# A change to a kernel

A Trainium2 kernel in raw Bass. Each change is traced through the code before it is run; then its result is given, and at the end why.

## The inputs

From the reference program:

~~~python
kernel_name = 'mk_macaron_d2_jaxref_r8_84f7f8'
~~~

The reference program's inputs, by name, type and shape:

~~~text
L0_attn_x: float32 [2, 1024, 128]
L0_attn_Wq: float32 [128, 128]
L0_attn_Wk: float32 [128, 128]
L0_attn_Wv: float32 [128, 128]
L0_attn_Wo: float32 [128, 128]
L0_attn_Wg: float32 [16, 128]
L0_attn_bg: float32 [16]
L0_ffn_Wr: float32 [128, 8]
L0_ffn_br: float32 [8]
L0_ffn_W1: float32 [8, 128, 128]
L0_ffn_b1: float32 [8, 128]
L0_ffn_W2: float32 [8, 128, 128]
L0_ffn_b2: float32 [8, 128]
L1_attn_Wq: float32 [128, 128]
L1_attn_bq: float32 [128]
L1_attn_Wk: float32 [128, 128]
L1_attn_bk: float32 [128]
L1_attn_Wv: float32 [128, 128]
L1_attn_bv: float32 [128]
L1_attn_gamma: float32 [128]
L1_attn_beta: float32 [128]
L1_ffn_Wr: float32 [128, 8]
L1_ffn_W1: float32 [8, 128, 512]
L1_ffn_b1: float32 [8, 512]
L1_ffn_W2: float32 [8, 512, 128]
L1_ffn_b2: float32 [8, 128]
~~~

## The kernel

This version passes the check below. Parts that the changes do not touch are left out, as marked.

~~~python
from contextlib import ExitStack
import concourse.bass as bass
from concourse import mybir
ALU = mybir.AluOpType
ACT = mybir.ActivationFunctionType
AX = mybir.AxisListType
F32 = mybir.dt.float32
BF16 = mybir.dt.bfloat16
U32 = mybir.dt.uint32
I32 = mybir.dt.int32
P = 128
B, S = 2, 1024
N = B * S
T = N // P
TB = S // P
E = 8
CAP = N // E
F1 = 512
FB = F1 // P
NT = T + E - 1
H, DH = 16, 8
EPS = 1e-5
QSCALE = DH ** -0.5
BIG = 65536.0
# ... lines 25 to 27 left out
NG = H // 4
GR = B * NG
# ... lines 30 to 37 left out
LEAD = 2
VD = 1
VG = 3
AEND = 12
# ... lines 42 to 54 stand in the diff
        ("a1_wq", P), ("a1_wk", P), ("a1_wv", P), ("a1_bv", P), ("a1_gamma", P), ("a1_beta", P),
    ):
        COLS[name] = (at, width)
        at += width
    return at
# ... lines 60 to 65 stand in the diff
def units_of(group):
    return [(4 * group + g, h) for h in range(2) for g in range(4)]
def tiles_of_unit(h):
    return range(HQ * h, HQ * (h + 1))
def attention_turns():
    turns, last = [], None
    for hh, h in [x for G in range(GR) for x in units_of(G)]:
        for n, i in enumerate(tiles_of_unit(h)):
# ... lines 74 to 80 left out
def attention_plan():
    turns = attention_turns()
    plan, at, held = [], 0, []
# ... lines 84 to 86 left out
    ahead = turns.index(("M", 3, 0)) + 1 + LEAD
    rest = len(turns) - ahead
    while at < ahead:
        plan.append(turns[at])
# ... lines 91 to 115 left out
def macaron_kernel(nc, x_in, params, f1_pack, f1_b2, out):
    with ExitStack() as ctx:
        def sb(name, shape, dt=F32):
            return ctx.enter_context(nc.sbuf_tensor(name, shape, dt))
        def sem(name):
            return ctx.enter_context(nc.semaphore(name))
        X = sb("X", [P, T, P])
        XN = sb("XN", [P, T, P + 1])
        XNT = sb("XNT", [P, N])
        C = sb("C", [P, NCOL])
        TRI = sb("TRI", [P, P], BF16)
        ONES = sb("ONES", [P, P], BF16)
# ... lines 128 to 135 left out
        LG = sb("LG", [P, T, E])
        LMAX = sb("LMAX", [P, T])
        EX = sb("EX", [P, T, E])
        SUM = sb("SUM", [P, T])
        GATE = sb("GATE", [P, T])
        HIT = sb("HIT", [P, T * E])
        NTH = sb("NTH", [P, T * E])
        MASK = sb("MASK", [P, E, T])
        MASKB = sb("MASKB", [P, E * T], BF16)
        INCL = sb("INCL", [P, E * T])
        POS = sb("POS", [P, E * T])
        PRD = sb("PRD", [P, E, T])
        SLOT = sb("SLOT", [P, T])
        PLACE = sb("PLACE", [P, T])
        KEPT = sb("KEPT", [P, T])
        SCAT = sb("SCAT", [P, T])
# ... lines 152 to 162 stand in the diff
        ARENA = sb("ARENA", [P, 32768])
        class Carve:
            def __init__(self):
                self.at = 0
            def __call__(self, *shape):
# ... lines 168 to 170 left out
                a = ARENA[:, self.at:self.at + size]
                self.at += size
                assert self.at <= 32768
                return a
            def bf(self, size):
                a = ARENA[:, self.at:self.at + size // 2].bitcast(BF16)
                self.at += size // 2
                assert self.at <= 32768
# ... lines 179 to 182 left out
        XG = m(T * P).rearrange("p (t d) -> p t d", t=T)
        YG = m(T * P).rearrange("p (t d) -> p t d", t=T)
        XS = m(NT * (P + 1)).rearrange("p (t d) -> p t d", t=NT)
        XST = m(NT * P)
        EO = m(NT * P).rearrange("p (t d) -> p t d", t=NT)
# ... lines 188 to 205 left out
        MD = m(NPT * P).rearrange("p (r n) -> p r n", r=NPT)
        ZT = m(2 * S).rearrange("p (r n) -> p r n", r=2)
        m.at = max(m.at, SPLIT + 7 * 512 + 2 * 3 * N // 2)
# ... lines 209 to 224 left out
        PS = ctx.enter_context(nc.psum_tensor("PS", [P, 8, 512], F32))
        sx = [nc.dram_tensor("slots_x", [T * P, P], F32, kind="Internal").ap()] * 2
        sx += [nc.dram_tensor(f"slots_x{k}", [NT * P, P + 1], F32, kind="Internal").ap() for k in (2, 3)]
# ... lines 228 to 231 left out
        def col(name, k=None, n=None):
            at, width = COLS[name]
            if k is None:
                return C[:, at:at + width]
            return C[:, at + k:at + k + n]
# ... lines 237 to 247 left out
        dve_step = sem("dve_step")
# ... lines 249 to 257 left out
        xt_copied = sem("xt_copied")
        logits_done = sem("logits_done")
        lg_ready = sem("lg_ready")
        ex_ready = sem("ex_ready")
        mask_ready = sem("mask_ready")
        counts_done = sem("counts_done")
        index_ready = sem("index_ready")
        gath_ready = sem("gath_ready")
        owner_ready = sem("owner_ready")
        xg_ready = sem("xg_ready")
        scattered = sem("scattered")
# ... lines 269 to 320 left out
        z_scaled = sem("z_scaled")
# ... lines 322 to 378 left out
        def _(sp):
            for a in range(0, T, 4):
                sp.dma_start(X[:, a:a + 4, :], x_rows[:, a:a + 4, :]).then_inc(x_loaded[a // 4], 16)
# ... lines 382 to 393 left out
            def moe(kind, k):
                sp.wait_ge(scattered, 16 * T * (k + 1))
                for c, (a, b) in enumerate(chunks_of(kind)):
                    width = P if kind == "ffn0" else P + 1
                    sp.dma_start(XS[:, a:b, 0:width], sx_rows[k][:, a:b, :]).then_inc(xs_loaded[c], 16)
                if kind == "ffn0":
                    for e in range(E):
                        sp.wait_ge(eo_copied, before(k, E, NT) + e + 1)
                        sp.dma_start(sy_rows[:, 2 * e:2 * e + 2, :], EO[:, 2 * e:2 * e + 2, :]).then_inc(eo_stored, 16)
                    return
                sp.wait_ge(y_scattered, 16 * NT * (k - 1))
                for c in range(T // 4):
                    sp.dma_start(YG[:, 4 * c:4 * c + 4, :], ty_rows[:, 4 * c:4 * c + 4, :]).then_inc(y_loaded[c], 16)
            def soft():
# ... lines 408 to 437 left out
                for r in range(3):
                    sp.dma_start(K3[MR + r:MR + r + 1, :, :, :].rearrange("o r g n -> o (r g n)"),
                                 ONES[0:Q3R * 4 * S // P, :]).then_inc(ones_loaded, 16)
# ... lines 441 to 447 left out
                for x in plan:
# ... lines 449 to 455 left out
                    if x[0] == "V" and x[1] % NS == NS - 1:
                        G = x[1] // NS
                        if G + Q3R < GR:
# ... lines 459 to 461 left out
            for kind, ln, k in STAGES:
                if kind in ("ffn0", "ffn1"):
                    moe(kind, k)
                elif kind == "lin":
# ... lines 466 to 468 left out
            for t in range(0, T, 4):
                sp.wait_ge(x_updated, T * 3 + t + 4)
                sp.dma_start(out_rows[:, t:t + 4, :], X[:, t:t + 4, :]).then_inc(out_stored, 16)
            sp.wait_ge(out_stored, 16 * T // 4)
# ... lines 473 to 482 stand in the diff
                    return i
                def gates(c):
                    pe.wait_ge(rest_loaded, 16)
# ... lines 486 to 516 stand in the diff
                    a, b = chunks[c]
                    pe.wait_ge(xs_loaded[c], 16 * (k + 1 if c < 4 else k - 1))
                    if c >= 2:
                        pe.wait_ge(xs_copied, nb + c - 1)
                    for t in range(a, b):
                        i = nc.tensor.transpose(PS[:, c % 2, (t - a) * P:(t - a + 1) * P], XS[:, t, 0:P], ident)
                    i.then_inc(xs_turned, 1)
                base = before(k, E, NT)
                if kind == "ffn0":
                    pe.wait_ge(ffn0_loaded, 16)
                    w1, w2 = col("f0_w1"), col("f0_w2")
                    def up(e):
# ... lines 529 to 531 left out
                        nc.tensor.matmul(PS[:, 4 + e % 2, 0:CAP], w1[:, e * P:(e + 1) * P],
                                         XST[:, e * CAP:(e + 1) * CAP], start=True, stop=True).then_inc(hid_done, 1)
# ... lines 534 to 553 left out
                pe.wait_ge(owner_ready, k - 1)
# ... lines 555 to 586 left out
            def linear(ln):
                pe.wait_ge(xt_copied, 4 * ln + 4)
# ... lines 589 to 649 left out
            def soft(ln):
                pe.wait_ge(xt_copied, 4 * ln + 4)
# ... lines 652 to 664 left out
                def wait_slot(n):
# ... lines 666 to 670 left out
                    else:
                        pe.wait_ge(z_scaled, 2 * k + i + 1)
# ... lines 673 to 684 left out
                for x in plan:
# ... lines 686 to 703 left out
                    elif kind == "M":
                        pe.wait_ge(m_split, maxima_number[k, i] + 1)
                        at, width = unit_columns(i)
                        o = PS[0:width, bank, 0:P // 2].bitcast(BF16)
                        nc.tensor.transpose(o, M3[:, k % 4, at:at + width], IDB[:, :]).then_inc(m_turned, 1)
                    elif kind == "T":
                        pe.wait_ge(z_copied, 4 * (k + 1))
                        for c in range(8 * i, 8 * i + 8):
                            src = ZT[:, :, :].rearrange("p a (r c) -> p c a r", c=16)[:, c]
# ... lines 713 to 726 left out
                    elif kind == "V":
# ... lines 728 to 734 left out
                        if diag is None:
# ... lines 736 to 741 left out
                        for lo, hi, what in parts:
                            if what == "masked":
                                pe.wait_ge(b_masked, masked_before(k + 1))
                            for g in range(4):
                                b, h = head_number(4 * G + g)
                                r = (4 * k + g) % NPT
                                v, width = V9[:, b * TB + j, h, :], 9
                                probs = PT[:, r, lo:hi]
                                if what == "denominator":
                                    v, width = ONE8, 32
                                elif what == "masked":
                                    v, width, probs = v[:, 0:DH], DH, MD[:, r, :]
                                ins = nc.tensor.matmul(PS[32 * g:32 * g + width, 7, lo:hi], v, probs,
                                                       start=(what == "denominator" and st in (0, TB)),
                                                       stop=(j == TB - 1), skip_group_check=True)
                        ins.then_inc(pv_done, 1)
# ... lines 758 to 764 stand in the diff
                    linear(ln)
                else:
                    soft(ln)
        @block.scalar
        def _(act):
# ... lines 770 to 782 left out
            def norm_turned(ln, after_soft):
                ahead = ln in (0, 2, 4)
                if ahead:
                    std(0)
                for c in range(T // 4):
                    if ahead and c + 1 < T // 4:
                        std(c + 1)
                    if ln == 2 and c == 0:
                        copy_y(1)
                    if after_soft and c == T // 4 - 1:
                        std(c)
                    if not ahead and (not after_soft or c == T // 4 - 1):
                        std(c)
# ... lines 796 to 803 stand in the diff
                    a, b = chunks[c]
                    act.wait_ge(xs_turned, nb + c + 1)
                    nc.scalar.copy(XST[:, a * P:b * P], PS[:, c % 2, 0:(b - a) * P]).then_inc(xs_copied, 1)
                copy_turned(0)
                copy_turned(1)
                base = before(k, E, NT)
                if kind == "ffn0":
                    for e in range(E):
# ... lines 812 to 816 left out
                        nc.scalar.activation(HG[:, e % 2, 0:CAP], PS[:, 4 + e % 2, 0:CAP], ACT.Relu,
                                             bias=col("f0_b1", e, 1)).then_inc(hid_active, 1)
                    return
                act.wait_ge(w_loaded, 16 * (E + 1))
                act.wait_ge(owner_ready, k - 1)
                def copy_w1(i):
                    owner = act.value_load(OWNERI[0:1, i:i + 1], min_val=0, max_val=E - 1)
                    if i >= 2:
                        act.wait_ge(hid_done, base + i - 1)
                    nc.scalar.copy(W1[:, i % 2, :], WT[:, bass.ds(owner * WB, F1)]).then_inc(w1_copied, 1)
                copy_w1(0)
                for i in range(NT):
# ... lines 829 to 832 left out
                    act.wait_ge(hid_biased, (k - 2) * NT + i + 1)
# ... lines 834 to 836 left out
            def linear():
                for c in range(4):
                    act.wait_ge(g_done, c + 1)
                    nc.scalar.activation(GT[:, c * 512:(c + 1) * 512], PS[:, 4 + c, :], ACT.Sigmoid,
                                         bias=col("a0_bg")).then_inc(g_ready, 1)
                for n in range(8):
# ... lines 843 to 852 left out
                    nc.scalar.activation(power, PS[:, bank, :], ACT.Exp, scale=scale).then_inc(exq_done, 1)
                copy_y(0)
            def soft():
                act.wait_ge(v9_ones, 1)
                nc.scalar.activation(BQS[:, :], col("a1_bq"), ACT.Copy, scale=S ** -0.5).then_inc(act_step, 1)
                act.wait_ge(act_step, 1)
                for n in range(8):
# ... lines 860 to 864 left out
                    nc.scalar.activation(QF[:, n % 4, :], PS[:, n % 4, :], ACT.Identity,
                                         bias=(BQS[:, :], col("a1_bk"))[w], scale=(S ** -0.5, 1.0)[w]).then_inc(qf_done, 1)
                    act.wait_ge(qf_done, n + 1)
                    nc.scalar.copy(PART[:, w, 0, four], QF[:, n % 4, :]).then_inc(part0_done, 1)
                for x in plan:
                    kind, k, i = x
                    if kind == "M":
# ... lines 872 to 875 left out
                        width = unit_columns(i)[1]
# ... lines 877 to 907 left out
        def _(dve):
            steps = [0]
            def link(ins):
                steps[0] += 1
                ins.then_inc(dve_step, 1)
                dve.wait_ge(dve_step, steps[0])
            stds = 0
            def stats(src, t):
                return nc.vector.bn_stats(STATS[:, t, :], src[:, t, :])
            def aggregated(c, last_stats):
                link(last_stats)
# ... lines 919 to 926 left out
            def inverse(c, number):
                dve.wait_ge(std_ready, number)
                r = RSTD[:, 4 * c:4 * c + 4]
                link(nc.vector.reciprocal(r, r))
            def norm(c, last_stats):
                inverse(c, variances(c, last_stats))
            def write_xn(c):
# ... lines 934 to 940 stand in the diff
                    for c in range(T // 4):
                        this = number
                        if c + 1 < T // 4:
                            number = variances(c + 1, before_norm(c + 1))
                        inverse(c, this)
                        write_xn(c)
                    return
# ... lines 948 to 953 stand in the diff
                nc.vector.tensor_copy(IDB[:, :], col("ident")).then_inc(consts_made, 1)
                nc.vector.memset(ONES[:, :], 1.0).then_inc(consts_made, 1)
                ids = col("ids")
                nc.vector.tensor_copy(FILL[:, P:P + 1].bitcast(U32), ids[:, T:T + 1]).then_inc(fill_made, 1)
                nc.vector.tensor_copy(XN[:, :, P:P + 1].rearrange("p t o -> p (t o)").bitcast(U32), ids[:, 0:T]
                                      ).then_inc(ids_made, 1)
            def after_load(c):
# ... lines 961 to 963 left out
                for t in range(4 * c, 4 * c + 4):
                    last = stats(X, t)
                return last
            def add_expert(k, t):
# ... lines 968 to 971 left out
                nc.vector.scalar_tensor_tensor(out=X[:, t, :], in0=YG[:, t, :], scalar=EFF[:, t:t + 1],
                                               in1=X[:, t, :], op0=ALU.mult, op1=ALU.add).then_inc(x_updated, 1)
# ... lines 974 to 1006 left out
            def after_soft(c):
                dve.wait_ge(z_scaled, GR)
# ... lines 1009 to 1012 left out
                return stats_of(X, c)
            def whole_chunks(piece):
                if piece == 0:
                    dve.wait_ge(z_scaled, GR // 2)
                if piece == 16:
                    dve.wait_ge(z_scaled, 3 * GR // 4)
# ... lines 1019 to 1026 left out
                elif 5 <= piece < 13 or 19 <= piece < 23:
                    c, part = divmod(piece - 5, 4) if piece < 13 else (2, piece - 19)
                    if part == 0:
                        scaled(c)
                    elif part == 1:
                        dve.wait_ge(first_roots, 1 if piece < 13 else 3)
                        attention_added(c)
                    elif part == 2:
                        aggregated(c, stats_of(X, c)).then_inc(first_vars, 1)
# ... lines 1036 to 1110 stand in the diff
                    dve.wait_ge(ffn0_loaded, 16)
                    for e in range(E):
                        dve.wait_ge(eo_done, base + e + 1)
                        nc.vector.tensor_tensor(
                            EO[:, 2 * e:2 * e + 2, :],
                            PS[:, 6 + e % 2, 0:2 * P].rearrange("p (s d) -> p s d", s=2),
                            col("f0_b2", e * P, P).unsqueeze(1).to_broadcast([P, 2, P]), ALU.add
                        ).then_inc(eo_copied, 1)
                else:
                    dve.wait_ge(w_loaded, 16 * (E + 1))
                    dve.wait_ge(owner_ready, k - 1)
                    owner = {}
                    def biased(i):
                        owner[i] = dve.value_load(OWNERI[0:1, i:i + 1], min_val=0, max_val=E - 1)
# ... lines 1125 to 1127 left out
                        b1 = WT[:, bass.ds(owner[i] * WB + F1 + FB * P, FB)].unsqueeze(2).to_broadcast([P, FB, P])
                        nc.vector.tensor_tensor(HB[:, i % 2, :].rearrange("p (f n) -> p f n", f=FB),
                                                PS[:, 4 + i % 2, :].rearrange("p (f n) -> p f n", f=FB), b1,
                                                ALU.add).then_inc(hid_biased, 1)
                    biased(0)
                    for i in range(NT):
                        if i + 1 < NT:
                            biased(i + 1)
                        dve.wait_ge(eo_done, base + i + 1)
                        nc.vector.tensor_tensor(EO[:, i, :], PS[:, 6 + i % 2, 0:P], B2[:, bass.ds(owner[i] * P, P)],
                                                ALU.add).then_inc(eo_copied, 1)
            def linear():
# ... lines 1140 to 1151 left out
                for n in range(B * DH):
# ... lines 1153 to 1162 left out
                    if n + 1 < B * DH:
                        nc.vector.tensor_tensor_scan(ST[:, n % 2, :], GT[:, b * S:(b + 1) * S], in_bank(n), 0.0,
                                                     ALU.mult, ALU.add).then_inc(state_done, 1)
                n, low, high = B * DH - 1, slice(0, 512), slice(512, S)
                gate, state = GT[:, S:2 * S], ST[:, n % 2, :]
                nc.vector.tensor_tensor_scan(state[:, low], gate[:, low], in_bank(n)[:, low], 0.0,
                                             ALU.mult, ALU.add).then_inc(state_done, 1)
                dve.wait_ge(state_done, n + 1)
                nc.vector.tensor_tensor_scan(state[:, high], gate[:, high], in_bank(n)[:, high], state[:, 511:512],
                                             ALU.mult, ALU.add).then_inc(state_done, 1)
# ... lines 1173 to 1175 left out
            def soft():
# ... lines 1177 to 1185 left out
                for c in range(4):
                    dve.wait_ge(vproj_done, c + 1)
                    nc.vector.tensor_tensor(
# ... lines 1189 to 1191 left out
                        ALU.add).then_inc(v9_ready, 1)
                z_steps = 0
                for x in plan:
                    kind, k, i = x
                    if kind == "A":
# ... lines 1197 to 1200 left out
                        nc.vector.tensor_reduce(NM[:, k % 4, i:i + 1],
                                                PS[:, slot:slot + 2, :].rearrange("p b n -> p (b n)"),
                                                AX.X, ALU.max, negate=True).then_inc(a_max, 1)
                    elif kind == "Z":
                        whole_chunks(k)
                    elif kind == "T":
# ... lines 1207 to 1211 left out
                        if 2 * k + i >= 1:
                            dve.wait_ge(z_scaled, 2 * k + i)
                        link(nc.vector.reciprocal(RD[:, :, :], ps[:, :, :, 8]))
                        nc.vector.tensor_tensor(zz, ps[:, :, :, 0:DH],
                                                RD[:, :, :].unsqueeze(3).to_broadcast([P, 8, 4, DH]),
# ... lines 1217 to 1223 stand in the diff
                        return after_moe(k, c)
                elif kind == "lin":
                    linear()
                    before_norm = after_linear
                else:
                    soft()
                    before_norm = after_soft
            for t in range(T):
                add_expert(3, t)
# ... lines 1233 to 1248 stand in the diff
                        pool.indirect_dma_start(ty, bass.IndirectOffsetOnAxis(ap=XS[:, i, P:P + 1].bitcast(U32), axis=0),
# ... lines 1250 to 1256 stand in the diff
                                            bass.IndirectOffsetOnAxis(ap=GATHI[:, t:t + 1], axis=0),
                                            bounds_check=slots - 1, oob_is_err=False).then_inc(gathered[t], 16)
            def linear():
                for n in range(B * DH):
# ... lines 1261 to 1266 left out
                    nc.gpsimd.tensor_tensor(QS[:, n % 8, 0:w], QT[:, b * S:b * S + w], ST[:, n % 2, 0:w], ALU.mult
                                            ).then_inc(qs_done, 1)
            def soft():
# ... lines 1270 to 1289 left out
                for c in range(T // 4):
                    four = X[:, 4 * c:4 * c + 4, :]
                    beta = col("a1_beta").unsqueeze(1).to_broadcast([P, 4, P])
                    nc.gpsimd.tensor_tensor(four, four, beta, ALU.add).then_inc(beta_added, 1)
                def inverse_roots(low, high, count):
                    pool.wait_ge(first_vars, count)
# ... lines 1296 to 1306 left out
                for x in plan:
# ... lines 1308 to 1310 left out
                    if kind == "S":
# ... lines 1312 to 1321 left out
                        nc.gpsimd.tensor_tensor(m2, rest, m1, ALU.subtract).then_inc(m_split, 1)
# ... lines 1323 to 1334 left out
            for kind, ln, k in STAGES:
                if kind in ("ffn0", "ffn1"):
                    moe(kind, k)
                elif kind == "lin":
# ... lines 1339 to 1341 left out
def kernel(**inputs):
    import numpy as np
    import concourse.bacc as _bacc
    from concourse.bass_utils import run_bass_kernel_spmd as _run
    g = {k: np.asarray(v) for k, v in inputs.items()}
    x = np.ascontiguousarray(g["L0_attn_x"].reshape(N, P))
    f = np.float32
    def rows(v):
        return np.broadcast_to(v.reshape(1, -1), (P, v.size))
    k, q = np.arange(P)[:, None], np.arange(P)[None, :]
    w1, w2 = g["L1_ffn_W1"], g["L1_ffn_W2"]
    part = {
        "ident": (k == q).astype(f), "tri": -(k > q).astype(f),
# ... lines 1355 to 1361 stand in the diff
        "a1_bq": g["L1_attn_bq"][:, None], "a1_bk": g["L1_attn_bk"][:, None],
        "f0_w1": g["L0_ffn_W1"].transpose(1, 0, 2).reshape(P, E * P),
        "f0_w2": g["L0_ffn_W2"].transpose(1, 0, 2).reshape(P, E * P),
        "f0_b2": rows(g["L0_ffn_b2"]),
        "a0_wq": g["L0_attn_Wq"].T, "a0_wk": g["L0_attn_Wk"].T,
        "a0_wg": np.repeat(g["L0_attn_Wg"].T, DH, axis=1),
        "a0_wv": np.repeat(g["L0_attn_Wv"].T.reshape(P, H, DH).transpose(0, 2, 1)[..., None], DH, axis=3).reshape(P, DH * P),
        "a0_wo": g["L0_attn_Wo"].T.reshape(H, 2, 4, P).transpose(2, 1, 0, 3).reshape(P, P),
        "hsum": (np.arange(32)[None, None, :] == 16 * np.arange(2)[None, :, None] + np.arange(P)[:, None, None] // DH
                 ).astype(f).reshape(P, 64),
        "a1_wq": g["L1_attn_Wq"].T, "a1_wk": g["L1_attn_Wk"].T, "a1_wv": g["L1_attn_Wv"].T,
        "a1_bv": rows(g["L1_attn_bv"]), "a1_gamma": rows(g["L1_attn_gamma"]), "a1_beta": rows(g["L1_attn_beta"]),
    }
    for name, (_, width) in COLS.items():
        assert part[name].shape == (P, width), (name, part[name].shape)
    params = np.ascontiguousarray(np.concatenate([part[name] for name in COLS], axis=1))
    pack = np.ascontiguousarray(np.concatenate([
        w1, w2.reshape(E, FB, P, P).transpose(0, 2, 1, 3).reshape(E, P, FB * P),
        g["L1_ffn_b1"].reshape(E, FB, P).transpose(0, 2, 1)], axis=2))
    b2 = np.ascontiguousarray(rows(g["L1_ffn_b2"]))
# ... lines 1382 to 1388 left out
~~~

## The check

Each version is built for the chip and then run in the instruction-level simulator with its race detector on. The run must end, and the outputs must be finite and agree with the reference within bounds. A version can fail by a data race, a semaphore race, a deadlock, NaN or inf, wrong values, a read of memory that it has not written, or a refusal by the build. The simulator fills memory that was never written with NaN and refuses most reads of bytes that still belong to an earlier tile. The race detector takes semaphore waits and drains, with what follows from them, as order. Queue order serves between TensorE's matmuls and transposes, except in the row-tile case below; on another engine it does not order a compute instruction's write after an earlier compute instruction's read, whatever the distance. It also counts as data races, when nothing orders them, two engines on one PSUM bank and 32-partition quadrant, reads included; two matmuls from different row tiles of one tiling mode into one bank and quadrant; and two Pool instructions in which different Q7 cores both read or both write the same 16 partitions, the cores being counted from each operand's start partition. A wait on an engine's compute instruction covers its earlier compute instructions. Most reads of SBUF or PSUM bytes last written under another tensor's name are refused, padding included.

## Change 1, to the kernel above

~~~diff
--- before.py
+++ after.py
@@ -42,13 +42,15 @@
 STEPS = [(0, j) for j in range(TB)] + [(1, j) for j in range(TB)]
 NS = len(STEPS)
 Z0 = 3
+HALVES = ((0, T // 2), (T // 2, T))
+PARTS = (HALVES, HALVES, HALVES, ((0, T),))
 ZSTEPS = [GR // 2 * NS + Z0 + n for n in range(16)] + [3 * GR // 4 * NS + Z0 + n for n in range(9)]
 ROOTS = {4: (0, 8, 2), 13: (0, 8, 4), 18: (8, 12, 5), 23: (8, 12, 6)}
 COLS = {}
 def _columns():
     at = 0
     for name, width in (
-        ("ident", P), ("tri", P), ("r8", P), ("r16", P), ("e256", P), ("jt", P), ("ti", NT * E), ("ids", T + 1),
+        ("ident", P), ("tri", P), ("r8", P), ("r16", P), ("e256", P), ("jt", P), ("ti", NT * 2 * E), ("ids", T + 1),
         ("f0_wr", E), ("f0_br", E), ("f0_b1", E), ("f1_wr", E), ("a0_bg", 1), ("a1_bq", 1), ("a1_bk", 1),
         ("f0_w1", E * P), ("f0_w2", E * P), ("f0_b2", E * P),
         ("a0_wq", P), ("a0_wk", P), ("a0_wg", P), ("a0_wv", DH * P), ("a0_wo", P), ("hsum", 2 * 32),
@@ -60,6 +62,8 @@
 NCOL = _columns()
 EARLY = COLS["f0_w1"][0]
 FFN0 = COLS["a0_wq"][0]
+def part_number(k, p):
+    return sum(len(x) for x in PARTS[:k]) + p + 1
 def head_of(group, g):
     u, ab = (group % NG) // 2, group % 2
     return 8 * u + 2 * g + ab
@@ -152,11 +156,18 @@
         GATH = sb("GATH", [P, T])
         EFF = sb("EFF", [P, T])
         CMP = sb("CMP", [P, E, T])
+        COUNT = sb("COUNT", [P, E])
         TILES = sb("TILES", [P, E])
-        ENDS = sb("ENDS", [P, E])
+        TILES2 = sb("TILES2", [P, E])
+        FRESH = sb("FRESH", [P, E])
+        ENDS = sb("ENDS", [P, 2 * E])
         BASE = sb("BASE", [P, E])
-        CMP2 = sb("CMP2", [P, NT, E])
+        SKIP = sb("SKIP", [P, E])
+        FULL = sb("FULL", [P, E])
+        FROM = sb("FROM", [P, E])
+        CMP2 = sb("CMP2", [P, NT, 2 * E])
         OWNER = sb("OWNER", [P, NT])
+        OVER = sb("OVER", [P, NT])
         OWNERI = sb("OWNERI", [P, NT], I32)
         SCATI = sb("SCATI", [P, T], U32)
         GATHI = sb("GATHI", [P, T], U32)
@@ -473,10 +484,12 @@
         @block.tensor
         def _(pe):
             ident = col("ident")
-            def norm_turned(ln, kind):
+            def norm_turned(ln, kind, k):
                 wr = col("f0_wr" if kind == "ffn0" else "f1_wr")
                 def logits(c):
                     pe.wait_ge(xt_copied, 4 * ln + c + 1)
+                    if k < 3 and c == 2:
+                        pe.wait_ge(lg_ready, part_number(k, 0))
                     for t in range(4 * c, 4 * c + 4):
                         i = nc.tensor.matmul(PS[:, 2, t * E:(t + 1) * E], XNT[:, t * P:(t + 1) * P], wr,
                                              start=True, stop=True)
@@ -486,31 +499,56 @@
                     pe.wait_ge(xt_copied, 4 * ln + c + 1)
                     nc.tensor.matmul(PS[:, 4 + c, :], col("a0_wg"), XNT[:, c * 512:(c + 1) * 512],
                                      start=True, stop=True).then_inc(g_done, 1)
-                if ln == 5:
-                    pe.wait_ge(z_scaled, GR)
-                for c in range(T // 4):
+                def turn(c):
                     pe.wait_ge(xn_ready, T * ln + 4 * c + 4)
                     if 4 * ln + c >= 2:
                         pe.wait_ge(xt_copied, 4 * ln + c - 1)
                     for t in range(4 * c, 4 * c + 4):
                         i = nc.tensor.transpose(PS[:, c % 2, (t % 4) * P:(t % 4 + 1) * P], XN[:, t, 0:P], ident)
                     i.then_inc(xt_turned, 1)
-                    if kind in ("ffn0", "ffn1") and c >= 1 and (ln < 5 or c == 1):
-                        logits(c - 1)
-                    if ln == 5 and c == T // 4 - 2:
-                        logits(c - 1)
-                        logits(c)
-                    if kind == "lin" and c >= 1:
-                        gates(c - 1)
-                if kind == "lin":
-                    gates(T // 4 - 1)
-                if kind in ("ffn0", "ffn1"):
-                    logits(T // 4 - 1).then_inc(logits_done, 1)
+                if ln == 5:
+                    pe.wait_ge(z_scaled, GR)
+                    turn(0)
+                    turn(1)
+                    logits(0)
+                    turn(2)
+                    logits(1)
+                    logits(2)
+                    turn(3)
+                    logits(3).then_inc(logits_done, 1)
+                    counts(k, 0)
+                elif kind in ("ffn0", "ffn1"):
+                    turn(0)
+                    turn(1)
+                    logits(0)
+                    logits(1).then_inc(logits_done, 1)
+                    turn(2)
+                    if kind == "ffn0":
+                        turn(3)
+                        logits(2)
+                        counts(k, 0)
+                    else:
+                        counts(k, 0)
+                        turn(3)
+                        logits(2)
+                    logits(3).then_inc(logits_done, 1)
+                    counts(k, 1)
+                else:
+                    for c in range(T // 4):
+                        turn(c)
+                        if kind == "lin" and c >= 1:
+                            gates(c - 1)
+                    if kind == "lin":
+                        gates(T // 4 - 1)
+            def counts(k, p):
+                a, b = PARTS[k][p]
+                mask = MASKB[:, a * E:b * E]
+                at, width = 2 * a * E, (b - a) * E
+                pe.wait_ge(mask_ready, part_number(k, p))
+                nc.tensor.matmul(PS[:, 3, at:at + width], TRI[:, :], mask, start=True, stop=True)
+                nc.tensor.matmul(PS[:, 3, at + width:at + 2 * width], ONES[:, :], mask, start=True,
+                                 stop=True).then_inc(counts_done, 1)
             def moe(kind, ln, k):
-                pe.wait_ge(mask_ready, k + 1)
-                nc.tensor.matmul(PS[:, 3, 0:P], TRI[:, :], MASKB[:, :], start=True, stop=True)
-                nc.tensor.matmul(PS[:, 3, P:2 * P], ONES[:, :], MASKB[:, :], start=True,
-                                 stop=True).then_inc(counts_done, 1)
                 chunks = chunks_of(kind)
                 nb = before(k, len(chunks_of("ffn0")), len(chunks_of("ffn1")))
                 def turn(c):
@@ -758,7 +796,7 @@
             pe.wait_ge(early_loaded, 16)
             pe.wait_ge(consts_made, 3)
             for kind, ln, k in STAGES:
-                norm_turned(ln, kind)
+                norm_turned(ln, kind, k)
                 if kind in ("ffn0", "ffn1"):
                     moe(kind, ln, k)
                 elif kind == "lin":
@@ -796,8 +834,13 @@
                     act.wait_ge(xt_turned, 4 * ln + c + 1)
                     nc.scalar.copy(XNT[:, c * 512:(c + 1) * 512], PS[:, c % 2, :]).then_inc(xt_copied, 1)
             def moe(kind, k):
-                act.wait_ge(lg_ready, k + 1)
-                nc.scalar.activation(EX[:, :, :], LG[:, :, :], ACT.Exp).then_inc(ex_ready, 1)
+                if kind == "ffn0":
+                    for p, (a, b) in enumerate(PARTS[k]):
+                        act.wait_ge(lg_ready, part_number(k, p))
+                        nc.scalar.activation(EX[:, a:b, :], LG[:, a:b, :], ACT.Exp).then_inc(ex_ready, 1)
+                else:
+                    act.wait_ge(lg_ready, part_number(k, len(PARTS[k]) - 1))
+                    nc.scalar.activation(EX[:, :, :], LG[:, :, :], ACT.Exp).then_inc(ex_ready, 1)
                 chunks = chunks_of(kind)
                 nb = before(k, len(chunks_of("ffn0")), len(chunks_of("ffn1")))
                 def copy_turned(c):
@@ -934,7 +977,7 @@
                 for t in range(4 * c, 4 * c + 4):
                     nc.vector.tensor_scalar(XN[:, t, 0:P], X[:, t, :], MV[:, t, 0:1], RSTD[:, t:t + 1],
                                             ALU.subtract, ALU.mult).then_inc(xn_ready, 1)
-            def normed(before_norm, ahead):
+            def normed(before_norm, ahead, between=None):
                 first = T // 4 - 1 if before_norm == after_soft else 0
                 if ahead:
                     number = variances(0, before_norm(0))
@@ -948,6 +991,8 @@
                 for c in range(first, T // 4):
                     norm(c, before_norm(c))
                     write_xn(c)
+                    if c == 2 and between is not None:
+                        between()
             def constants():
                 dve.wait_ge(early_loaded, 16)
                 nc.vector.tensor_copy(TRI[:, :], col("tri")).then_inc(consts_made, 1)
@@ -1036,75 +1081,136 @@
                 else:
                     dve.wait_ge(first_roots, 2 if piece < 16 else 4)
                     write_xn(piece - 14 if piece < 16 else 2)
-            def over_e(a):
-                return a.rearrange("p (t e) -> p e t", e=E)
+            def chosen(k, p):
+                a, b = PARTS[k][p]
+                n, flat = b - a, slice(a * E, b * E)
+                dve.wait_ge(logits_done, part_number(k, p))
+                logits = PS[:, 2, flat].rearrange("p (t e) -> p t e", e=E)
+                lg = LG[:, a:b, :]
+                if k < 2:
+                    br = col("f0_br").unsqueeze(1).to_broadcast([P, n, E])
+                    link(nc.vector.tensor_tensor(lg, logits, br, ALU.add))
+                else:
+                    link(nc.vector.tensor_copy(lg, logits))
+                link(nc.vector.tensor_reduce(LMAX[:, a:b], lg, AX.X, ALU.max))
+                nc.vector.tensor_tensor(lg, lg, LMAX[:, a:b].unsqueeze(2).to_broadcast([P, n, E]),
+                                        ALU.subtract).then_inc(lg_ready, 1)
+                dve.wait_ge(lg_ready, part_number(k, p))
+                link(nc.vector.tensor_scalar(HIT[:, flat], lg.rearrange("p t e -> p (t e)"), -(2.0 ** -25), None,
+                                             ALU.is_ge))
+                link(nc.vector.tensor_tensor_scan(NTH[:, flat], col("r8", 0, n * E), HIT[:, flat], 0.0,
+                                                  ALU.mult, ALU.add))
+                over_e = "p (t e) -> p e t"
+                link(nc.vector.scalar_tensor_tensor(out=MASK[:, :, a:b], in0=NTH[:, flat].rearrange(over_e, e=E),
+                                                    scalar=1.0, in1=HIT[:, flat].rearrange(over_e, e=E),
+                                                    op0=ALU.is_equal, op1=ALU.mult))
+                nc.vector.tensor_copy(MASKB[:, flat].rearrange("p (e t) -> p e t", e=E), MASK[:, :, a:b]
+                                      ).then_inc(mask_ready, 1)
+            def gated(k, p):
+                a, b = (0, T) if k >= 2 else PARTS[k][p]
+                dve.wait_ge(ex_ready, 2 * k + p + 1 if k < 2 else k + 3)
+                link(nc.vector.tensor_reduce(SUM[:, a:b], EX[:, a:b, :], AX.X, ALU.add))
+                link(nc.vector.reciprocal(GATE[:, a:b], SUM[:, a:b]))
+            def ranked(k, p):
+                a, b = PARTS[k][p]
+                n, flat = b - a, slice(a * E, b * E)
+                dve.wait_ge(counts_done, part_number(k, p))
+                at, width = 2 * a * E, n * E
+                behind, total = PS[:, 3, at:at + width], PS[:, 3, at + width:at + 2 * width]
+                restart = col("r8" if n == 8 else "r16", 0, width)
+                link(nc.vector.tensor_tensor_scan(INCL[:, flat], restart, total, 0.0, ALU.mult, ALU.add))
+                link(nc.vector.tensor_tensor(POS[:, flat], INCL[:, flat], behind, ALU.add))
+                by_e = "p (e t) -> p e t"
+                return POS[:, flat].rearrange(by_e, e=E), INCL[:, flat].rearrange(by_e, e=E)[:, :, n - 1:n]
+            def spread(a, n):
+                return a.unsqueeze(2).to_broadcast([P, E, n])
+            def slots0(k, p):
+                a, b = PARTS[k][p]
+                part, n = slice(a, b), b - a
+                by_t = PRD[:, :, part].rearrange("p e t -> p t e")
+                chosen(k, p)
+                gated(k, p)
+                link(nc.vector.tensor_tensor(PRD[:, :, part], col("e256").rearrange("p (e t) -> p e t", e=E)[:, :, part],
+                                             MASK[:, :, part], ALU.mult))
+                link(nc.vector.tensor_reduce(SLOT[:, part], by_t, AX.X, ALU.add))
+                pos, count = ranked(k, p)
+                if p == 0:
+                    link(nc.vector.tensor_copy(COUNT[:, :].unsqueeze(2), count))
+                else:
+                    link(nc.vector.tensor_tensor(pos, pos, spread(COUNT[:, :], n), ALU.add))
+                link(nc.vector.tensor_tensor(PRD[:, :, part], pos, MASK[:, :, part], ALU.mult))
+                link(nc.vector.tensor_reduce(PLACE[:, part], by_t, AX.X, ALU.add))
+                link(nc.vector.tensor_scalar(KEPT[:, part], PLACE[:, part], float(CAP), None, ALU.is_lt))
+                link(nc.vector.tensor_tensor(SLOT[:, part], SLOT[:, part], PLACE[:, part], ALU.add))
+                link(nc.vector.scalar_tensor_tensor(out=SCAT[:, part], in0=KEPT[:, part], scalar=-BIG,
+                                                    in1=SLOT[:, part], op0=ALU.mult, op1=ALU.add))
+                link(nc.vector.tensor_scalar(SCAT[:, part], SCAT[:, part], BIG, None, ALU.add))
+                nc.vector.tensor_copy(SCATI[:, part], SCAT[:, part]).then_inc(index_ready, 1)
+                for t in range(a, b):
+                    nc.vector.tensor_scalar(XG[:, t, :], XN[:, t, 0:P], GATE[:, t:t + 1], None,
+                                            ALU.mult).then_inc(xg_ready, 1)
+                link(nc.vector.tensor_tensor(GATH[:, part], SLOT[:, part], KEPT[:, part], ALU.mult))
+                nc.vector.tensor_copy(GATHI[:, part], GATH[:, part]).then_inc(gath_ready, 1)
+                link(nc.vector.scalar_tensor_tensor(out=EFF[:, part], in0=GATE[:, part], scalar=0.5,
+                                                    in1=KEPT[:, part], op0=ALU.mult, op1=ALU.mult))
+            def tiles_needed(out, ends):
+                link(nc.vector.tensor_tensor(CMP[:, :, :], ends.to_broadcast([P, E, T]),
+                                             col("jt").rearrange("p (e t) -> p e t", e=E), ALU.is_gt))
+                link(nc.vector.tensor_reduce(out, CMP[:, :, :], AX.X, ALU.add))
+            def slots1(k, p):
+                a, b = PARTS[k][p]
+                part, n = slice(a, b), b - a
+                slots = PRD[:, :, part]
+                chosen(k, p)
+                pos, count = ranked(k, p)
+                if p == 0:
+                    tiles_needed(TILES[:, :], count)
+                    link(nc.vector.tensor_tensor_scan(ENDS[:, 0:E], col("r16", 1, E), TILES[:, :], 0.0,
+                                                      ALU.mult, ALU.add))
+                    link(nc.vector.tensor_tensor(BASE[:, :], ENDS[:, 0:E], TILES[:, :], ALU.subtract))
+                    link(nc.vector.tensor_scalar(SKIP[:, :], BASE[:, :], float(P), -1.0, ALU.mult, ALU.add))
+                    link(nc.vector.tensor_tensor(slots, pos, spread(SKIP[:, :], n), ALU.add))
+                else:
+                    link(nc.vector.tensor_tensor(COUNT[:, :].unsqueeze(2), COUNT[:, :].unsqueeze(2), count, ALU.add))
+                    tiles_needed(TILES2[:, :], COUNT[:, :].unsqueeze(2))
+                    link(nc.vector.tensor_tensor(FRESH[:, :], TILES2[:, :], TILES[:, :], ALU.subtract))
+                    link(nc.vector.tensor_tensor_scan(ENDS[:, E:2 * E], col("r16", 1, E), FRESH[:, :], ENDS[:, E - 1:E],
+                                                      ALU.mult, ALU.add))
+                    link(nc.vector.tensor_tensor(SKIP[:, :], ENDS[:, E:2 * E], TILES2[:, :], ALU.subtract))
+                    link(nc.vector.tensor_tensor(SKIP[:, :], SKIP[:, :], BASE[:, :], ALU.subtract))
+                    link(nc.vector.tensor_scalar(SKIP[:, :], SKIP[:, :], float(P), None, ALU.mult))
+                    link(nc.vector.tensor_tensor(pos, pos, spread(FULL[:, :], n), ALU.subtract))
+                    link(nc.vector.scalar_tensor_tensor(out=slots, in0=pos, scalar=0.0, in1=spread(SKIP[:, :], n),
+                                                        op0=ALU.is_gt, op1=ALU.mult))
+                    link(nc.vector.tensor_tensor(pos, pos, spread(FROM[:, :], n), ALU.add))
+                    link(nc.vector.tensor_tensor(slots, slots, pos, ALU.add))
+                link(nc.vector.tensor_tensor(slots, slots, MASK[:, :, part], ALU.mult))
+                link(nc.vector.tensor_reduce(SLOT[:, part], slots.rearrange("p e t -> p t e"), AX.X, ALU.add))
+                nc.vector.tensor_copy(SCATI[:, part], SLOT[:, part]).then_inc(index_ready, 1)
+                if b < T:
+                    link(nc.vector.tensor_copy(COUNT[:, :].unsqueeze(2), count))
+                    link(nc.vector.scalar_tensor_tensor(out=FULL[:, :], in0=TILES[:, :], scalar=float(P),
+                                                        in1=COUNT[:, :], op0=ALU.mult, op1=ALU.subtract))
+                    link(nc.vector.tensor_scalar(FROM[:, :], ENDS[:, 0:E], float(P), -1.0, ALU.mult, ALU.add))
+            def owners(k):
+                m = E * len(PARTS[k])
+                cmp = CMP2[:, :, 0:m]
+                link(nc.vector.tensor_tensor(cmp, col("ti").rearrange("p (i e) -> p i e", e=2 * E)[:, :, 0:m],
+                                             ENDS[:, 0:m].unsqueeze(1).to_broadcast([P, NT, m]), ALU.is_ge))
+                link(nc.vector.tensor_reduce(OWNER[:, :], cmp, AX.X, ALU.add))
+                if len(PARTS[k]) == 2:
+                    link(nc.vector.tensor_scalar(OVER[:, :], OWNER[:, :], float(E), -float(E), ALU.is_ge, ALU.mult))
+                    link(nc.vector.tensor_tensor(OWNER[:, :], OWNER[:, :], OVER[:, :], ALU.add))
+                nc.vector.tensor_scalar(OWNERI[:, :], OWNER[:, :], float(E - 1), None, ALU.min
+                                        ).then_inc(owner_ready, 1)
             def moe(kind, k):
-                dve.wait_ge(logits_done, k + 1)
-                logits = PS[:, 2, 0:T * E].rearrange("p (t e) -> p t e", e=E)
                 if kind == "ffn0":
-                    br = col("f0_br").unsqueeze(1).to_broadcast([P, T, E])
-                    link(nc.vector.tensor_tensor(LG[:, :, :], logits, br, ALU.add))
+                    for p in range(len(PARTS[k])):
+                        slots0(k, p)
                 else:
-                    link(nc.vector.tensor_copy(LG[:, :, :], logits))
-                link(nc.vector.tensor_reduce(LMAX[:, :], LG[:, :, :], AX.X, ALU.max))
-                nc.vector.tensor_tensor(LG[:, :, :], LG[:, :, :], LMAX[:, :].unsqueeze(2).to_broadcast([P, T, E]),
-                                        ALU.subtract).then_inc(lg_ready, 1)
-                dve.wait_ge(lg_ready, k + 1)
-                link(nc.vector.tensor_scalar(HIT[:, :], LG[:, :, :].rearrange("p t e -> p (t e)"), -(2.0 ** -25), None,
-                                             ALU.is_ge))
-                link(nc.vector.tensor_tensor_scan(NTH[:, :], col("r8"), HIT[:, :], 0.0, ALU.mult, ALU.add))
-                link(nc.vector.scalar_tensor_tensor(out=MASK[:, :, :], in0=over_e(NTH[:, :]), scalar=1.0,
-                                                    in1=over_e(HIT[:, :]), op0=ALU.is_equal, op1=ALU.mult))
-                nc.vector.tensor_copy(MASKB[:, :], MASK[:, :, :].rearrange("p e t -> p (e t)")
-                                      ).then_inc(mask_ready, 1)
-                dve.wait_ge(ex_ready, k + 1)
-                link(nc.vector.tensor_reduce(SUM[:, :], EX[:, :, :], AX.X, ALU.add))
-                link(nc.vector.reciprocal(GATE[:, :], SUM[:, :]))
-                by_t = PRD[:, :, :].rearrange("p e t -> p t e")
-                if kind == "ffn0":
-                    link(nc.vector.tensor_tensor(PRD[:, :, :], col("e256").rearrange("p (e t) -> p e t", e=E),
-                                                 MASK[:, :, :], ALU.mult))
-                    link(nc.vector.tensor_reduce(SLOT[:, :], by_t, AX.X, ALU.add))
-                dve.wait_ge(counts_done, k + 1)
-                behind, total = PS[:, 3, 0:P], PS[:, 3, P:2 * P]
-                link(nc.vector.tensor_tensor_scan(INCL[:, :], col("r16"), total, 0.0, ALU.mult, ALU.add))
-                link(nc.vector.tensor_tensor(POS[:, :], INCL[:, :], behind, ALU.add))
-                pos = POS[:, :].rearrange("p (e t) -> p e t", e=E)
-                if kind == "ffn0":
-                    link(nc.vector.tensor_tensor(PRD[:, :, :], pos, MASK[:, :, :], ALU.mult))
-                    link(nc.vector.tensor_reduce(PLACE[:, :], by_t, AX.X, ALU.add))
-                    link(nc.vector.tensor_scalar(KEPT[:, :], PLACE[:, :], float(CAP), None, ALU.is_lt))
-                    link(nc.vector.tensor_tensor(SLOT[:, :], SLOT[:, :], PLACE[:, :], ALU.add))
-                    link(nc.vector.scalar_tensor_tensor(out=SCAT[:, :], in0=KEPT[:, :], scalar=-BIG, in1=SLOT[:, :],
-                                                        op0=ALU.mult, op1=ALU.add))
-                    link(nc.vector.tensor_scalar(SCAT[:, :], SCAT[:, :], BIG, None, ALU.add))
-                    nc.vector.tensor_copy(SCATI[:, :], SCAT[:, :]).then_inc(index_ready, 1)
-                    for t in range(T):
-                        nc.vector.tensor_scalar(XG[:, t, :], XN[:, t, 0:P], GATE[:, t:t + 1], None,
-                                                ALU.mult).then_inc(xg_ready, 1)
-                    link(nc.vector.tensor_tensor(GATH[:, :], SLOT[:, :], KEPT[:, :], ALU.mult))
-                    nc.vector.tensor_copy(GATHI[:, :], GATH[:, :]).then_inc(gath_ready, 1)
-                    link(nc.vector.scalar_tensor_tensor(out=EFF[:, :], in0=GATE[:, :], scalar=0.5, in1=KEPT[:, :],
-                                                        op0=ALU.mult, op1=ALU.mult))
-                else:
-                    ends = INCL[:, :].rearrange("p (e t) -> p e t", e=E)[:, :, T - 1:T].to_broadcast([P, E, T])
-                    link(nc.vector.tensor_tensor(CMP[:, :, :], ends, col("jt").rearrange("p (e t) -> p e t", e=E),
-                                                 ALU.is_gt))
-                    link(nc.vector.tensor_reduce(TILES[:, :], CMP[:, :, :], AX.X, ALU.add))
-                    link(nc.vector.tensor_tensor_scan(ENDS[:, :], col("r16", 1, E), TILES[:, :], 0.0,
-                                                      ALU.mult, ALU.add))
-                    link(nc.vector.tensor_tensor(BASE[:, :], ENDS[:, :], TILES[:, :], ALU.subtract))
-                    link(nc.vector.tensor_scalar(BASE[:, :], BASE[:, :], float(P), -1.0, ALU.mult, ALU.add))
-                    link(nc.vector.tensor_tensor(PRD[:, :, :], pos, BASE[:, :].unsqueeze(2).to_broadcast([P, E, T]),
-                                                 ALU.add))
-                    link(nc.vector.tensor_tensor(PRD[:, :, :], PRD[:, :, :], MASK[:, :, :], ALU.mult))
-                    link(nc.vector.tensor_reduce(SLOT[:, :], by_t, AX.X, ALU.add))
-                    nc.vector.tensor_copy(SCATI[:, :], SLOT[:, :]).then_inc(index_ready, 1)
-                    link(nc.vector.tensor_tensor(CMP2[:, :, :], col("ti").rearrange("p (i e) -> p i e", e=E),
-                                                 ENDS[:, :].unsqueeze(1).to_broadcast([P, NT, E]), ALU.is_ge))
-                    link(nc.vector.tensor_reduce(OWNER[:, :], CMP2[:, :, :], AX.X, ALU.add))
-                    nc.vector.tensor_scalar(OWNERI[:, :], OWNER[:, :], float(E - 1), None, ALU.min
-                                            ).then_inc(owner_ready, 1)
+                    slots1(k, len(PARTS[k]) - 1)
+                    owners(k)
+                    gated(k, 0)
                     link(nc.vector.tensor_scalar(EFF[:, :], GATE[:, :], 0.5, None, ALU.mult))
                 base = before(k, E, NT)
                 if kind == "ffn0":
@@ -1217,7 +1323,7 @@
                                                 ALU.mult).then_inc(z_scaled, 1)
             before_norm = after_load
             for kind, ln, k in STAGES:
-                normed(before_norm, ln in (0, 2, 4))
+                normed(before_norm, ln in (0, 2, 4), lambda: slots1(k, 0) if ln == 3 else None)
                 if kind in ("ffn0", "ffn1"):
                     moe(kind, k)
                     def before_norm(c, k=k):
@@ -1233,16 +1339,17 @@
         @block.gpsimd
         def _(pool):
             def moe(kind, k):
-                pool.wait_ge(index_ready, k + 1)
                 src = XG if kind == "ffn0" else XN
                 slots = tiles_of(kind) * P
                 pool.wait_ge(slots_filled[k if k > 1 else 0], 16)
-                for t in range(T):
-                    if kind == "ffn0":
-                        pool.wait_ge(xg_ready, T * k + t + 1)
-                    pool.indirect_dma_start(sx[k], bass.IndirectOffsetOnAxis(ap=SCATI[:, t:t + 1], axis=0),
-                                            src[:, t, :], None, bounds_check=slots - 1, oob_is_err=False
-                                            ).then_inc(scattered, 16)
+                for p, (a, b) in enumerate(PARTS[k]):
+                    pool.wait_ge(index_ready, part_number(k, p))
+                    for t in range(a, b):
+                        if kind == "ffn0":
+                            pool.wait_ge(xg_ready, T * k + t + 1)
+                        pool.indirect_dma_start(sx[k], bass.IndirectOffsetOnAxis(ap=SCATI[:, t:t + 1], axis=0),
+                                                src[:, t, :], None, bounds_check=slots - 1, oob_is_err=False
+                                                ).then_inc(scattered, 16)
                 if kind == "ffn1":
                     for i in range(NT):
                         pool.wait_ge(eo_copied, before(k, E, NT) + i + 1)
@@ -1250,7 +1357,7 @@
                                                 EO[:, i, :], None, bounds_check=N - 1, oob_is_err=False
                                                 ).then_inc(y_scattered, 16)
                     return
-                pool.wait_ge(gath_ready, k + 1)
+                pool.wait_ge(gath_ready, 2 * k + 2)
                 pool.wait_ge(eo_stored, 16 * before(k + 1, E, NT))
                 for t in range(T):
                     pool.indirect_dma_start(YG[:, t, :], None, sy[0:slots, :],
@@ -1355,7 +1462,7 @@
         "r8": rows((np.arange(P) % E != 0).astype(f)), "r16": rows((np.arange(P) % T != 0).astype(f)),
         "e256": rows((np.arange(P) // T * CAP).astype(f)), "jt": rows((np.arange(P) % T * P).astype(f)),
         "ids": np.concatenate([P * q[:, :T] + k, np.full((P, 1), BIG)], axis=1).astype(f),
-        "ti": rows((np.arange(NT * E) // E).astype(f)),
+        "ti": rows((np.arange(NT * 2 * E) // (2 * E)).astype(f)),
         "f0_wr": g["L0_ffn_Wr"], "f0_br": rows(g["L0_ffn_br"]), "f0_b1": g["L0_ffn_b1"].T,
         "f1_wr": g["L1_ffn_Wr"],
         "a0_bg": np.repeat(g["L0_attn_bg"], DH)[:, None],
~~~

### Trace

1. The hunks, in order.
- `HALVES`, `PARTS`: k = 0, 1, 2 route in halves (0,8), (8,16); k = 3 in one part.
- Column `ti` grows from NT·E = 184 to 368.
- `part_number`: k=0 gives 1,2; k=1 gives 3,4; k=2 gives 5,6; k=3 gives 7.
- New SBUF tensors COUNT, TILES2, FRESH, SKIP, FULL, FROM, OVER; ENDS becomes [P,16], CMP2 [P,23,16].
- PE `norm_turned`: new order of `turn`, `logits` (bank 2), `counts` (bank 3); new wait on `lg_ready`; `counts` leaves `moe`.
- ACT `moe`: Exp per half for ffn0, once for ffn1.
- DVE `normed`: `between()` after chunk 2.
- DVE `chosen`, `gated`, `ranked`, `slots0`, `slots1`, `owners`; `slots1(k, 0)` runs early at ln == 3.
- Pool: scatter per part on `index_ready`; `gath_ready` waits for 2k+2.
- Host: `ti` has 16 entries per tile.

2. Stages. `STAGES` is left out. The printed `x_updated, T * 3`, `ln == 5`, `ln == 3` and `add_expert(3, t)` fit ffn0 (ln 0, k 0), lin (1), ffn0 (2, k 1), ffn1 (3, k 2), soft (4), ffn1 (5, k 3). The k of the lin and soft stages is not printed; `logits` is never called there, and the lambda returns None unless ln == 3.

3. Semaphore counts. `logits_done`: 1,2 | 3,4 | 5,6 | 7, matching `part_number`. `lg_ready`, `mask_ready`, `counts_done`, `index_ready` each rise once per part to 7. `ex_ready`: ACT gives 1,2,3,4 for ffn0, then 5, 6. `gated` waits 2k+p+1 = 1..4, then k+3 = 5, 6. These agree. `gath_ready` rises twice per ffn0 stage; Pool waits 2 and 4. `xg_ready` still counts t = 0..15 in order. Each semaphore has a single incrementing engine.

4. Bank 2: can PE write logits while DVE reads them? Part 0: `chosen` waits `logits_done` ≥ 1, attached to the last matmul of `logits(1)`, and reads columns 0:64. PE's `logits(2)` writes 64:96 only after `pe.wait_ge(lg_ready, part_number(k, 0))`; that increment rides on a DVE instruction later than the PSUM read. `logits(3)` follows in PE order. The next stage's `logits(0)` comes after `counts(k, 1)`, which waited `mask_ready` for part 1, later than the second read. For k = 3 DVE reads only after `logits(3)`. Bank 2 holds.

5. Bank 3, k = 0. `counts(0,0)`: at 0, width 64, writes 0:64 and 64:128, raises `counts_done` to 1. `counts(0,1)`: at 128, writes 128:256 after `mask_ready` ≥ 2. DVE reads bank 3 in `ranked(0,0)`, inside `slots0(0,0)`; `mask_ready` = 2 is raised in `chosen(0,1)`, inside `slots0(0,1)`, later on DVE and behind `link` waits. So the second write follows the first read. For k = 2, `ranked(2,0)` runs in `between`, `chosen(2,1)` later in `moe`: same order. The next `counts(k+1,0)` waits a mask made after `ranked(k,1)`. Every matmul has `start=True, stop=True`, so cleared bits lose nothing. The last `counts` of a stage now sits before PE's `moe`, with nothing else between; its wait moved with it.

6. Deadlock, ffn0. PE: turn 0, 1, logits 0, 1, turn 2, 3, then `lg_ready`. DVE finishes `normed` (needing ACT `std`), then `chosen(k,0)`. ACT copies all four chunks, then waits `lg_ready`. `logits(2)` needs copy 2 and `lg_ready`; `logits(3)` needs copy 3, which needs turn 3, already issued. `counts(k,0)` needs the mask of `chosen(k,0)`; DVE's `gated` needs ACT's Exp, which needs copy 3 and `lg_ready`, neither behind `counts`. `counts(k,1)` needs `chosen(k,1)`, which needs `logits(3)`, issued before. No cycle.

7. Deadlock, ln 3. DVE: chunks 0..2, `slots1(2,0)`, chunk 3. `slots1(2,0)` needs `logits_done` 5 (xt_copied ≥ 13, 14) and `counts_done` 5. PE reaches `counts(2,0)` after turn 2, needing `xn_ready` ≥ 60, written before `between`. ACT (not ahead): std 0, copy 0, std 1, copy 1, std 2, copy 2, std 3. Copies 0 and 1 precede std 3, which alone waits on DVE's chunk 3. PE's turn 3 waits `xn_ready` ≥ 64 after `counts(2,0)`. The chain resolves.

8. Early writes at ln 3 against k = 1 readers. `slots1(2,0)` writes LG, SCATI, MASKB halves. ACT's Exp of k = 1 was waited by `gated(1,1)`. MASKB readers are covered by `counts_done` 4. SCATI is read by the k = 1 scatter; `add_expert` for chunks 0..2 precedes, and depends on gathers that follow `eo_stored`, `xs_loaded` and `scattered` ≥ 32·16; its own wait lines are left out. EFF, which `add_expert` of chunk 3 still needs, is not written by `slots1`. Pool scatters XN tiles 0..7, written before `index_ready` 5; chunk 3 writes tiles 12..15 only.

9. ACT against DVE for ffn0. Exp reads LG[:, 0:8] and DVE later writes LG[:, 8:16]: disjoint, and `gated(k,0)` waited. EX of the previous stage is read before the `lg_ready` that releases the new Exp. For k = 2 the Exp waits `lg_ready` 6, both halves written.

10. Unlinked DVE neighbours. The MASKB copy, SCATI copy and XG writes carry no `link`, but their sources are next written only after later linked instructions, whose wait covers them. `owners` ends unlinked on OWNERI, then `gated` touches other tensors. In `slots1`, COUNT is copied from `count`, a view of INCL[:, 0:64], which part 1 (INCL[:, 64:128]) leaves alone.

11. First reads. COUNT: written at p = 0 in both paths. FULL, FROM, TILES, BASE, ENDS[:, 0:8]: written in `slots1(2,0)`, FULL and FROM since b = 8 < 16. For k = 3, m = 8 reads ENDS[:, 0:8] only. `r8` restarts every 8 columns, fitting (e t) with t = 8.

12. Values, ffn0. TRI is −(k > q), so pos is the inclusive scan minus tokens on later partitions, 1-based; part 1 adds part 0's count, giving the same rank as the whole scan. `e256` sliced by part still gives 256·e.

13. Values, ffn1 k = 2. Take an expert with 100 tokens in half 0, 200 in half 1, BASE = 2: TILES = 1, ENDS1 = 3, FULL = 28, FROM = 383, TILES2 = 3, FRESH = 2. Rank r = 1: 1 − 28 + 383 = 356 = 256 − 1 + 101, the next free slot; r = 28 gives 383, the tile's last. For r = 29, SKIP = 128·(ENDS2 − 3 − 2) is added to 384: 128·(ENDS2 − 2), the first fresh tile, since ENDS2 − FRESH is its start. Total tiles ≤ 23 = NT. Owner: a tile below ENDS1[7] counts under 8 (ENDS2 ≥ ENDS1[7] adds none); a later tile counts 8 + e, and OVER removes 8; unused tiles clamp to 7. k = 3 repeats the old arithmetic with SKIP for BASE.

14. Operands and space. Each DVE instruction has one PSUM input; a scan with an SBUF initial value is a [P,1] pointer. The MASKB copy writes bf16 to SBUF. Growth is about 1.7 KiB per partition (736 B in C, 736 B in CMP2, small tensors); several allocations are left out, so no total can be formed.

15. Weighing. No race, cycle, unwritten read or wrong slot was found. The riskiest new access is PE's `logits(2)` into bank 2 beside DVE's part-0 read, closed by `pe.wait_ge(lg_ready, part_number(k, 0))`. Remaining risk lies in unseen waits and SBUF room. The version is expected to pass.

Verdict before the run: it passes the check (chance of passing: 77 in 100).

### Result

The version passed the check. It also gave the right result on a Trainium2 chip.

## Why change 1 passed

A near version failed with a data race:

~~~text
PsumBankConflict: PSUM bank conflict (core 0): PE WRITE(PS) and the earlier DVE READ(PS) both use PSUM bank 2, partitions 0-31, and nothing orders them: the earlier instruction is DVE instruction #58 and engine PE is only synchronized with DVE instructions through #57.
Prior Instruction I-9640 : DVE TensorTensor wait:S[logits_done]>=1 out=[dt.float32@LG_set:[[128, 128], [1, 64]]] in=[dt.float32@PS_set+1024:[[4096, 128], [1, 64]], dt.float32@C_set+1161:[[6628, 128], [0, 8], [1, 8]]] op=AluOpType.add  update:S[dve_step]++1
[cut]
~~~

From that version to this one:

~~~diff
--- before.py
+++ after.py
@@ -489,4 +489,6 @@
                 def logits(c):
                     pe.wait_ge(xt_copied, 4 * ln + c + 1)
+                    if k < 3 and c == 2:
+                        pe.wait_ge(lg_ready, part_number(k, 0))
                     for t in range(4 * c, 4 * c + 4):
                         i = nc.tensor.matmul(PS[:, 2, t * E:(t + 1) * E], XNT[:, t * P:(t + 1) * P], wr,
~~~

The rule that decides the case comes from the Trainium skill, page "PSUM — Partial Sum Buffer": two engines may not touch one bank and quadrant at once, even at disjoint columns. The message agrees with it.

The change splits routing into halves, so bank 2 is read while more logits are still due. `chosen(0, 0)` reads `PS[:, 2, flat]`, columns 0:64, once `logits_done` reaches 1. `logits(2)` writes columns 64:96 of that bank. In the kernel before the change all logits of a stage were written before its one `logits_done` increment, so the read followed every write.

The near version lacks `pe.wait_ge(lg_ready, part_number(k, 0))`. Its message names the earlier access, I-9640: the DVE add that waits `logits_done>=1`, reads 64 PSUM columns at +1024 (bank 2) and writes LG. PE was ordered only through DVE #57, and the read is #58. The PE write is cut from the message; it is likely the first matmul of `logits(2)`, whose only other wait is on `xt_copied`, raised by ScalarE.

`lg_ready` rises on the subtract two DVE instructions after the read, behind two `link` waits, so the added wait covers it. `logits(3)` follows in TensorE order. For k = 3, `logits_done` rises only after `logits(3)`, hence `k < 3`. A chip run of the near version: not run.

The trace in hindsight. The forecast was right. Step 4 decided it: it set the part-0 read of columns 0:64 against the write of 64:96 and closed it with the `lg_ready` wait; step 15 named the same line.

Step 8's figure "`scattered` ≥ 32·16" stands: for k = 1 the wait is `16 * T * (k + 1)` = 512, which equals 32·16.

Steps 2, 8 and 14 rested on left-out lines: `STAGES`, the waits of `add_expert`, and the unprinted allocations. The pass and the correct chip result settle SBUF room and those waits for this input.

To carry over. When a stage is split into parts that share one PSUM bank at different columns, check that before each later part's matmuls TensorE has waited, directly or through another engine, on a semaphore raised by the reading engine after its read of the earlier part; a wait on the matmul's own inputs need not give that order, and here the one on `xt_copied`, raised by ScalarE, does not.
